# A change to a kernel

A Trainium2 kernel in Tile for eight cores. Each change is traced through the code before it is run; then its result is given, and at the end why.

## The inputs

From the reference program:

~~~python
kernel_name = 'mk_xattn_ffn_d1_seqx_r4_d2e700'
~~~

The reference program's inputs, by name, type and shape, before any split over the cores:

~~~text
x: bfloat16 [4, 512, 256]
ctx_1024: bfloat16 [4, 64, 256]
L0_xattn_Wq: bfloat16 [256, 256]
L0_xattn_bq: bfloat16 [256]
L0_xattn_Wk: bfloat16 [256, 256]
L0_xattn_bk: bfloat16 [256]
L0_xattn_Wv: bfloat16 [256, 256]
L0_xattn_bv: bfloat16 [256]
L0_xattn_We: bfloat16 [256, 256]
L0_xattn_be: bfloat16 [256]
L0_ffn_router_w: bfloat16 [256, 8]
L0_ffn_router_b: bfloat16 [8]
L0_ffn_expert_up: bfloat16 [8, 1024, 256]
L0_ffn_expert_down: bfloat16 [8, 256, 1024]
~~~

## The kernel

This version passes the check below.

~~~python
import contextlib
from concourse import mybir
from concourse import bass
from concourse.libnrt import PhysicalAddress, get_dma_mask_from_physical, logical_to_physical_core_id
ACT = mybir.ActivationFunctionType
ALU = mybir.AluOpType
AX = mybir.AxisListType
ET = mybir.EngineType
BF = mybir.dt.bfloat16
F32 = mybir.dt.float32
I32 = mybir.dt.int32
U32 = mybir.dt.uint32
def input_shard_spec():
    return {
        "x": (("core_a", "core_b"), "hbm", None),
        "ctx_1024": (("core_a", "core_b"), None, None),
        "L0_ffn_expert_up": (None, ("core_a", "core_b", "hbm"), None),
        "L0_ffn_expert_down": ("hbm", None, ("core_a", "core_b")),
    }
def kernel(tc, ins, outs):
    nc = tc.nc
    x = ins["x"]
    ctx = ins["ctx_1024"]
    pre = "L0_xattn_"
    out = outs[0]
    NE = 8
    with contextlib.ExitStack() as es:
        cp = es.enter_context(tc.sbuf_pool(name="consts", bufs=1))
        wp = es.enter_context(tc.sbuf_pool(name="weights", bufs=1))
        sp = es.enter_context(tc.sbuf_pool(name="work", bufs=1))
        hp = es.enter_context(tc.sbuf_pool(name="hid", bufs=5))
        pS = es.enter_context(tc.psum_pool(name="pS", bufs=2))
        pO = es.enter_context(tc.psum_pool(name="pO", bufs=1))
        pB = es.enter_context(tc.psum_pool(name="pB", bufs=2))
        es.enter_context(tc.manual_schedule(engines={ET.PE, ET.Activation, ET.DVE, ET.Pool, ET.SP}))
        def ps_s(shape, dt, name):
            return pS.tile(shape, dt, name=name, tag="s")
        def ps_o(i, shape, dt, name):
            return pO.tile(shape, dt, name=name, tag=f"o{i}")
        def ps_b(shape, dt, name):
            return pB.tile(shape, dt, name=name, tag="b")
        xt = sp.tile([128, 2, 256], BF, name="xt")
        ctx_sb = sp.tile([64, 256], BF, name="ctx_sb")
        wq = wp.tile([128, 2, 256], BF, name="wq")
        wk = wp.tile([128, 2, 256], BF, name="wk")
        wv = wp.tile([128, 2, 256], BF, name="wv")
        we = wp.tile([128, 2, 256], BF, name="we")
        rw = wp.tile([128, 2, 8], BF, name="rw")
        bqb = cp.tile([128, 256], BF, name="bqb")
        bkb = cp.tile([128, 256], BF, name="bkb")
        bvb = cp.tile([128, 256], BF, name="bvb")
        beb = cp.tile([128, 256], BF, name="beb")
        rbb = cp.tile([128, 8], BF, name="rbb")
        def wview(n):
            return ins[n][:, :].rearrange("(k p) d -> p k d", p=128)
        def bview(n, w):
            return ins[n][:].rearrange("(o d) -> o d", o=1).to_broadcast([128, w])
        nc.scalar.preload_act_table_set("natural_log_exp_and_others")
        up_nat = wp.tile([128, NE, 256], BF, name="up_nat")
        dn_nat = wp.tile([128, 2, 4, 256], BF, name="dn_nat")
        nc.sync.dma_start(out=xt[:], in_=x[0].rearrange("(t p) d -> p t d", p=128))
        nc.scalar.dma_start(out=ctx_sb[:], in_=ctx[0])
        nc.sync.dma_start(out=wq[:], in_=wview(pre + "Wq"))
        nc.scalar.dma_start(out=wk[:], in_=wview(pre + "Wk"))
        nc.sync.dma_start(out=bqb[:], in_=bview(pre + "bq", 256))
        nc.scalar.dma_start(out=bkb[:], in_=bview(pre + "bk", 256))
        nc.sync.dma_start(out=up_nat[:], in_=ins["L0_ffn_expert_up"][:, :, :].rearrange("e f d -> f e d"))
        nc.sync.dma_start(out=wv[:], in_=wview(pre + "Wv"))
        nc.sync.dma_start(out=bvb[:], in_=bview(pre + "bv", 256))
        for k in range(2):
            nc.sync.dma_start(out=dn_nat[:, k], in_=ins["L0_ffn_expert_down"][:, k * 128:(k + 1) * 128, :].rearrange("e p f -> p e f"))
        nc.sync.dma_start(out=rw[:], in_=ins["L0_ffn_router_w"][:, :].rearrange("(k p) e -> p k e", p=128))
        nc.sync.dma_start(out=rbb[:], in_=bview("L0_ffn_router_b", 8))
        nc.sync.dma_start(out=we[:], in_=wview(pre + "We"))
        nc.sync.dma_start(out=beb[:], in_=bview(pre + "be", 256))
        ident = cp.tile([128, 128], BF, name="ident")
        tri = cp.tile([128, 128], BF, name="tri")
        ones = cp.tile([128, 128], BF, name="ones")
        one0 = cp.tile([128, 256], BF, name="one0")
        zer = cp.tile([128, 512], BF, name="zer")
        mask = cp.tile([128, 8], BF, name="mask")
        sel = cp.tile([128, 4, 2, 64], BF, name="sel")
        iota256 = cp.tile([128, 256], BF, name="iota256")
        iota512 = cp.tile([128, 512], mybir.dt.int16, name="iota512")
        outTs = sp.tile([128, 2, 768], BF, name="outTs")
        o7 = sp.tile([128, 2, 256], BF, name="o7")
        iota8 = cp.tile([128, 4, 2], F32, name="iota8")
        eps = cp.tile([128, 1], F32, name="eps")
        zero8 = cp.tile([128, 8], F32, name="zero8")
        vbd = sp.tile([128, 8, 2, 17], BF, name="vbd")
        negm = sp.tile([128, 2, 2, 128], BF, name="negm")
        nc.vector.memset(eps[:], 1e-5)
        nc.vector.memset(one0[:], 0.0)
        nc.vector.memset(one0[0:1, :], 1.0)
        nc.vector.memset(vbd[:], 0.0)
        nc.vector.memset(vbd[0:64, :, 0, 16:17], 1.0)
        nc.vector.memset(vbd[64:128, :, 1, 16:17], 1.0)
        nc.vector.memset(negm[:], 0.0)
        nc.vector.memset(zero8[:], 0.0)
        nc.gpsimd.memset(ones[:], 1.0)
        nc.gpsimd.affine_select(out=ident[:], in_=ones[:], compare_op=ALU.is_equal, fill=0.0, base=0, pattern=[[-1, 128]], channel_multiplier=1)
        nc.gpsimd.memset(mask[:], 0.25)
        nc.gpsimd.affine_select(out=mask[:], in_=mask[:], compare_op=ALU.is_ge, fill=0.0, base=0, pattern=[[-16, 8]], channel_multiplier=1)
        nc.gpsimd.affine_select(out=mask[:], in_=mask[:], compare_op=ALU.is_ge, fill=0.0, base=15, pattern=[[16, 8]], channel_multiplier=-1)
        nc.gpsimd.memset(sel[:], 1.0)
        nc.gpsimd.affine_select(out=sel[:], in_=sel[:], compare_op=ALU.is_equal, fill=0.0, base=0, pattern=[[-2, 4], [-1, 2], [0, 64]], channel_multiplier=1)
        nc.gpsimd.affine_select(out=tri[:], in_=ones[:], compare_op=ALU.is_ge, fill=0.0, base=0, pattern=[[1, 128]], channel_multiplier=-1)
        nc.gpsimd.iota(iota8[:], pattern=[[1, 4], [4, 2]], base=0, channel_multiplier=0, allow_small_or_imprecise_dtypes=True)
        nc.gpsimd.iota(iota256[:], pattern=[[1, 256]], base=1, channel_multiplier=0, allow_small_or_imprecise_dtypes=True)
        every = sp.tile([128, 2, 8, 256], BF, name="every")
        up_own = [wp.tile([128, 2, 2, 128], BF, name=f"up_own{g}") for g in range(4)]
        dn_own = [wp.tile([128, 2, 256], BF, name=f"dn_own{g}") for g in range(4)]
        up_all = [wp.tile([128, 8, 512], BF, name=f"up_all{g}") for g in range(4)]
        dn_all = [wp.tile([128, 8, 512], BF, name=f"dn_all{g}") for g in range(4)]
        cc = es.enter_context(tc.collective(
            replica_groups=[list(range(8))], sems=10,
            shared_outs=[t_[:] for t_ in up_all] + [t_[:] for t_ in dn_all] + [every[:]]))
        sem_i = [0]
        def bcast(dst, src):
            cs = cc.sems[sem_i[0]]
            sem_i[0] += 1
            inc = cc.remote_dma_broadcast_einops(dst, src, remote_sem=cs, repeat="R p f -> S p R f")
            cc.wait_inc(cs, inc, acquire=[dst])
        w_ps = {}
        def up_tp(g, pool=ps_s):
            tp = pool([128, 2, 2, 128], BF, f"tp_up{g}")
            for k in range(2):
                for e in range(2):
                    nc.tensor.transpose(tp[:, k, e, :], up_nat[:, g + 4 * e, k * 128:(k + 1) * 128], ident[:])
            w_ps["u", g] = tp
        def up_send(g, ev=nc.scalar.copy):
            ev(up_own[g][:], w_ps["u", g][:])
            bcast(up_all[g][:], up_own[g][:].rearrange("p k e f -> p (k e f)"))
        def dn_tp(g, pool=ps_s):
            tp = pool([128, 2, 256], BF, f"tp_dn{g}")
            for fh in range(2):
                for k in range(2):
                    nc.tensor.transpose(tp[:, fh, k * 128:(k + 1) * 128], dn_nat[:, k, g, fh * 128:(fh + 1) * 128], ident[:])
            w_ps["d", g] = tp
        def dn_send(g, ev=nc.scalar.copy):
            ev(dn_own[g][:], w_ps["d", g][:])
            bcast(dn_all[g][:], dn_own[g][:].rearrange("p h d -> p (h d)"))
        def up_w(e, k, f):
            return up_all[e // 2][:, f, (k * 2 + e % 2) * 128:(k * 2 + e % 2 + 1) * 128]
        def dn_w(e, f, d):
            o_ = (f % 2) * 256 + d * 128
            return dn_all[e // 2][:, (f // 2) * 2 + e % 2, o_:o_ + 128]
        warm_ps = ps_o(1, [128, 512], F32, "warm")
        def warm(n):
            for r in range(n):
                nc.tensor.matmul(warm_ps[:, 0:128], ones[:], ones[:], start=True, stop=True)
        warm(19)
        ctxT = sp.tile([128, 2, 2, 64], BF, name="ctxT")
        tpc = ps_s([128, 2, 64], BF, "tp_ctx")
        for k in range(2):
            nc.tensor.transpose(tpc[:, k, :], ctx_sb[:, k * 128:(k + 1) * 128], ident[0:64, 0:64])
        nc.scalar.copy(ctxT[:], tpc[:].unsqueeze(2).to_broadcast([128, 2, 2, 64]))
        warm(8)
        def ln_stats(srcs, tag):
            st = sp.tile([128, 2, 6], F32, name=f"st_{tag}")
            mv = sp.tile([128, 2, 2], F32, name=f"mv_{tag}")
            rs = sp.tile([128, 2], F32, name=f"rs_{tag}")
            for t in range(2):
                nc.vector.bn_stats(out=st[:, t, :], in_=srcs[t])
                nc.vector.bn_aggr(out=mv[:, t, :], in_=st[:, t, :])
                nc.scalar.activation(rs[:, t:t + 1], mv[:, t, 1:2], ACT.Ln, bias=eps[:])
                nc.scalar.activation(rs[:, t:t + 1], rs[:, t:t + 1], ACT.Exp, scale=-0.5)
            return mv, rs
        xn = sp.tile([128, 2, 256], BF, name="xn")
        xnT = sp.tile([128, 2, 2, 128], BF, name="xnT")
        qT = sp.tile([128, 2, 2, 128], BF, name="qT")
        mv1, rs1 = ln_stats([xt[:, t, :] for t in range(2)], "a")
        kps = ps_s([128, 2, 64], F32, "kps")
        for m in range(2):
            for k in range(2):
                nc.tensor.matmul(kps[:, m, :], wk[:, k, m * 128:(m + 1) * 128], ctxT[:, k, 0, :], start=(m == 0 and k == 0), stop=False, skip_group_check=True)
        for t in range(2):
            nc.vector.tensor_scalar(out=xn[:, t, :], in0=xt[:, t, :], scalar1=mv1[:, t, 0:1], scalar2=rs1[:, t:t + 1], op0=ALU.subtract, op1=ALU.mult)
            tp = ps_b([128, 2, 128], BF, "tp_x")
            for k in range(2):
                nc.tensor.transpose(tp[:, k, :], xn[:, t, k * 128:(k + 1) * 128], ident[:])
            nc.scalar.copy(xnT[:, t], tp[:])
            if t == 1:
                for m in range(2):
                    nc.tensor.matmul(kps[:, m, :], bkb[:, m * 128:(m + 1) * 128], one0[:, 0:64], start=False, stop=True, skip_group_check=True)
        kbd = [sp.tile([128, 8, 64], BF, name=f"kbd{m}") for m in range(2)]
        for m in range(2):
            nc.vector.tensor_tensor(
                out=kbd[m][:], in0=kps[:, m, :].unsqueeze(1).to_broadcast([128, 8, 64]),
                in1=mask[:].unsqueeze(2).to_broadcast([128, 8, 64]), op=ALU.mult)
        qps = [ps_o(t, [128, 2, 128], F32, f"qps{t}") for t in range(2)]
        for t in range(2):
            for m in range(2):
                for k in range(2):
                    nc.tensor.matmul(qps[t][:, m, :], wq[:, k, m * 128:(m + 1) * 128], xnT[:, t, k, :], start=(m == 0 and k == 0), stop=False, skip_group_check=True)
            for m in range(2):
                nc.tensor.matmul(qps[t][:, m, :], bqb[:, m * 128:(m + 1) * 128], one0[:, 0:128], start=False, stop=True, skip_group_check=True)
            nc.scalar.copy(qT[:, :, t, :], qps[t][:])
        nmT = sp.tile([128, 2, 256], BF, name="nmT")
        STs = []
        def scores(g, t):
            S = ps_s([128, 8, 64], F32, f"S{g}{t}") if g == 0 else ps_o(t, [128, 8, 64], F32, f"S{g}{t}")
            nc.tensor.matmul(S[:].rearrange("p h s -> p (h s)"), qT[:, g, t, :], kbd[g][:].rearrange("p h s -> p (h s)"), start=True, stop=True)
            nc.vector.tensor_reduce(out=negm[:, t, g, 0:8], in_=S[:], axis=AX.X, op=ALU.max, negate=True)
        def st_first(g):
            ST = ps_b([128, 4, 256], F32, f"ST{g}")
            for jj in range(4):
                nc.tensor.matmul(ST[:, jj, :], kbd[g][:, 2 * jj:2 * jj + 2, :].rearrange("p h s -> p (h s)"),
                                 qT[:, g].rearrange("p t n -> p (t n)"), start=(jj % 2 == 0), stop=False, skip_group_check=True)
            STs.append(ST)
        def nm_transpose(g):
            tp = ps_s([128, 2, 128], BF, f"tp_m{g}")
            for t in range(2):
                nc.tensor.transpose(tp[:, t, :], negm[:, t, g, :], ident[:])
            if g == 0:
                nc.scalar.copy(nmT[:, g, :], tp[:].rearrange("p t n -> p (t n)"))
            else:
                nc.vector.tensor_copy(out=nmT[:, g, :], in_=tp[:].rearrange("p t n -> p (t n)"))
        eT = sp.tile([128, 8, 256], BF, name="eT")
        def st_second(g):
            for jj in range(4):
                nc.tensor.matmul(STs[g][:, jj, :], sel[:, jj].rearrange("p c s -> p (c s)"), nmT[:, g, :],
                                 start=False, stop=True, skip_group_check=True)
        def st_exp(g):
            for hf in range(2):
                nc.scalar.activation(eT[:, g * 4 + hf * 2:g * 4 + hf * 2 + 2, :], STs[g][:, hf * 2:hf * 2 + 2, :], ACT.Exp)
        scores(0, 0)
        up_tp(0, ps_b)
        up_send(0)
        scores(0, 1)
        scores(1, 0)
        scores(1, 1)
        vps = ps_b([128, 256], F32, "vps")
        for k in range(2):
            nc.tensor.matmul(vps[:], ctxT[:, k].rearrange("p c s -> p (c s)"), wv[:, k, :], start=(k == 0), stop=False)
        nc.tensor.matmul(vps[:], one0[:, 0:128], bvb[:], start=False, stop=True)
        for c in range(2):
            nc.scalar.copy(vbd[c * 64:(c + 1) * 64, :, c, 0:16],
                           vps[c * 64:(c + 1) * 64, :].rearrange("p (j c d) -> p j c d", c=2, d=16)[:, :, c, :])
        st_first(0)
        nm_transpose(0)
        dn_tp(0)
        st_second(0)
        dn_send(0)
        st_exp(0)
        st_first(1)
        nc.gpsimd.iota(iota512[:], pattern=[[1, 512]], base=0, channel_multiplier=0, allow_small_or_imprecise_dtypes=True)
        nc.gpsimd.memset(zer[:], 0.0)
        nc.gpsimd.memset(outTs[:, :, 0:512], 0.0)
        nc.gpsimd.memset(o7[:], 0.0)
        nm_transpose(1)
        up_tp(1)
        up_send(1, nc.vector.tensor_copy)
        st_second(1)
        st_exp(1)
        dn_tp(1)
        dn_send(1)
        csum = ps_s([128, 8], F32, "csum")
        for k in range(2):
            nc.tensor.matmul(csum[:], ones[:], rw[:, k, :], start=(k == 0), stop=(k == 1))
        rwc = sp.tile([128, 2, 8], F32, name="rwc")
        rwh = sp.tile([128, 2, 8], BF, name="rwh")
        rwl = sp.tile([128, 2, 8], BF, name="rwl")
        nc.vector.scalar_tensor_tensor(out=rwc[:], in0=csum[:].unsqueeze(1).to_broadcast([128, 2, 8]), scalar=-1.0 / 256.0, in1=rw[:], op0=ALU.mult, op1=ALU.add)
        nc.vector.tensor_copy(out=rwh[:], in_=rwc[:])
        nc.vector.tensor_tensor(out=rwl[:], in0=rwc[:], in1=rwh[:], op=ALU.subtract)
        x2l = sp.tile([128, 256], BF, name="x2l")
        x2 = sp.tile([128, 2, 256], F32, name="x2")
        x2b = sp.tile([128, 2, 256], BF, name="x2b")
        xn2 = sp.tile([128, 2, 256], BF, name="xn2")
        x2T = sp.tile([128, 2, 2, 128], BF, name="x2T")
        oTs = sp.tile([128, 2, 2, 128], BF, name="oTs")
        def attn_av(g, t):
            ops = ps_o(t, [128, 4, 2, 17], F32, f"ops{g}{t}")
            for jj in range(4):
                j = g * 4 + jj
                nc.tensor.matmul(ops[:, jj].rearrange("p c d -> p (c d)"), eT[:, j, t * 128:(t + 1) * 128],
                                 vbd[:, j].rearrange("p c d -> p (c d)"), start=(jj == 0), stop=True, skip_group_check=True)
            rc = sp.tile([128, 8], F32, name=f"rc{g}{t}")
            o = sp.tile([128, 8, 16], BF, name=f"o{g}{t}")
            opv = ops.rearrange("p j c d -> p (j c) d")
            nc.vector.reciprocal(rc[:], opv[:, :, 16])
            nc.vector.tensor_tensor(out=o[:], in0=opv[:, :, 0:16], in1=rc[:].unsqueeze(2).to_broadcast([128, 8, 16]), op=ALU.mult)
            return o
        def attn_ot(g, t, o):
            tp = ps_s([128, 128], BF, f"tp_o{g}{t}")
            nc.tensor.transpose(tp[:], o[:].rearrange("p h d -> p (h d)"), ident[:])
            if g == 0 or t == 1:
                nc.vector.tensor_copy(out=oTs[:, g, t, :], in_=tp[:])
            else:
                nc.scalar.copy(oTs[:, g, t, :], tp[:])
        def attn_we(g, t):
            nc.tensor.matmul(aps[t][:], oTs[:, g, t, :], we[:, g, :], start=False, stop=(g == 1), skip_group_check=True)
        o00 = attn_av(0, 0)
        o01 = attn_av(0, 1)
        attn_ot(0, 0, o00)
        attn_ot(0, 1, o01)
        aps = [None, None]
        def aps_init(t):
            aps[t] = ps_b([128, 256], F32, f"aps{t}")
            for r in range(2 * t):
                nc.tensor.matmul(aps[t][:], ones[:], one0[:], start=True, stop=True, skip_group_check=True)
            nc.tensor.matmul(aps[t][:], ident[:], xt[:, t, :], start=True, stop=False, skip_group_check=True)
            nc.tensor.matmul(aps[t][:], one0[:, 0:128], beb[:], start=False, stop=False, skip_group_check=True)
            attn_we(0, t)
        aps_init(0)
        o10 = attn_av(1, 0)
        o11 = attn_av(1, 1)
        aps_init(1)
        attn_ot(1, 0, o10)
        attn_ot(1, 1, o11)
        attn_we(1, 0)
        attn_we(1, 1)
        oT_ps = [None, None]
        def zero_oT(i):
            oT_ps[i] = ps_o(i, [128, 2, 256], F32, f"oT_ps{i}")
            nc.tensor.matmul(oT_ps[i][:].rearrange("p d n -> p (d n)"), zer[:, 0:128], zer[:], start=True, stop=True)
        def rezero(i, n):
            for r in range(n):
                nc.tensor.matmul(oT_ps[i][:, r % 2, :], zer[:, 0:128], zer[:, 0:256], start=True, stop=True)
        st2 = sp.tile([128, 2, 6], F32, name="st2")
        mv2 = sp.tile([128, 2, 2], F32, name="mv2")
        rs2 = sp.tile([128, 2], F32, name="rs2")
        zero_oT(1)
        rezero(1, 2)
        nc.vector.bn_stats(out=st2[:, 0, :], in_=aps[0][:])
        nc.scalar.copy(x2b[:, 1, :], aps[1][:])
        nc.scalar.copy(x2b[:, 0, :], aps[0][:])
        nc.vector.bn_aggr(out=mv2[:, 0, :], in_=st2[:, 0, :])
        nc.vector.bn_stats(out=st2[:, 1, :], in_=aps[1][:])
        nc.vector.bn_aggr(out=mv2[:, 1, :], in_=st2[:, 1, :])
        for t in range(2):
            nc.scalar.activation(rs2[:, t:t + 1], mv2[:, t, 1:2], ACT.Ln, bias=eps[:])
            nc.scalar.activation(rs2[:, t:t + 1], rs2[:, t:t + 1], ACT.Exp, scale=-0.5)
        for t in (1, 0):
            tp = ps_s([128, 2, 128], BF, "tp_x2")
            for k in range(2):
                nc.tensor.transpose(tp[:, k, :], x2b[:, t, k * 128:(k + 1) * 128], ident[:])
            nc.vector.tensor_copy(out=x2T[:, t], in_=tp[:])
        for t in range(2):
            nc.scalar.copy(x2[:, t, :], aps[t][:])
        nc.gpsimd.tensor_tensor(out=x2l[:], in0=x2[:, 1, :], in1=x2b[:, 1, :], op=ALU.subtract)
        def make_xn2(t):
            nc.vector.tensor_scalar(out=xn2[:, t, :], in0=x2b[:, t, :], scalar1=mv2[:, t, 0:1], scalar2=rs2[:, t:t + 1], op0=ALU.subtract, op1=ALU.mult)
        make_xn2(0)
        rezero(1, 4)
        lps = ps_s([128, 2, 8], F32, "lps")
        for t in range(2):
            for k in range(2):
                for w_ in (rwh, rwl):
                    nc.tensor.matmul(lps[:, t, :], x2T[:, t, k, :], w_[:, k, :], start=(t == 0 and k == 0 and w_ is rwh), stop=(k == 1 and w_ is rwl), skip_group_check=True)
        up_tp(2)
        up_send(2)
        lg = sp.tile([128, 2, 8], F32, name="lg")
        for t in range(2):
            nc.vector.scalar_tensor_tensor(out=lg[:, t, :], in0=lps[:, t, :], scalar=rs2[:, t:t + 1], in1=rbb[:], op0=ALU.mult, op1=ALU.add)
        mx = sp.tile([128, 2, 8], F32, name="mx")
        mi = sp.tile([128, 2, 8], U32, name="mi")
        for t in range(2):
            nc.vector.max(out=mx[:, t, :], in_=lg[:, t, :])
        for t in range(2):
            nc.vector.max_index(out=mi[:, t, :], in_max=mx[:, t, :], in_values=lg[:, t, :])
        nmx = sp.tile([128, 2], F32, name="nmx")
        nc.vector.tensor_scalar(out=nmx[:], in0=mx[:, :, 0], scalar1=-1.0, scalar2=None, op0=ALU.mult)
        rezero(1, 8)
        oh = sp.tile([128, 2, 2, 8], F32, name="oh")
        nc.vector.tensor_tensor(out=oh[:].rearrange("p t k e -> p t k e"),
                                in0=iota8[:].rearrange("p l h -> p (l h)").unsqueeze(1).unsqueeze(1).to_broadcast([128, 2, 2, 8]),
                                in1=mi[:, :, 0:2].unsqueeze(3).to_broadcast([128, 2, 2, 8]), op=ALU.is_equal)
        M = sp.tile([128, 2, 8], BF, name="M")
        nc.vector.tensor_tensor(out=M[:], in0=oh[:, :, 0, :], in1=oh[:, :, 1, :], op=ALU.add)
        make_xn2(1)
        ex = sp.tile([128, 2, 8], F32, name="ex")
        for t in range(2):
            nc.scalar.activation(ex[:, t, :], mx[:, t, :], ACT.Exp, bias=nmx[:, t:t + 1])
        nc.scalar.preload_act_table(ACT.Gelu)
        rps = ps_s([128, 3, 8], F32, "rps")
        nc.tensor.matmul(rps[:, 2, :], ones[:], M[:, 0, :], start=True, stop=False, skip_group_check=True)
        nc.tensor.matmul(rps[:, 2, :], ones[:], M[:, 1, :], start=False, stop=True, skip_group_check=True)
        nc.tensor.matmul(rps[:, 0, :], tri[:], M[:, 0, :], start=False, stop=True, skip_group_check=True)
        nc.tensor.matmul(rps[:, 1, :], tri[:], M[:, 1, :], start=False, stop=False, skip_group_check=True)
        nc.tensor.matmul(rps[:, 1, :], ones[:], M[:, 0, :], start=False, stop=True, skip_group_check=True)
        ci = sp.tile([128, 16], I32, name="ci")
        cnt, ofi = ci[:, 0:8], ci[:, 8:16]
        nc.vector.tensor_scalar(out=cnt, in0=rps[:, 2, :], scalar1=1.0, scalar2=None, op0=ALU.max)
        rk = sp.tile([128, 2, 8], F32, name="rk")
        nc.vector.tensor_tensor(out=rk[:], in0=rps[:, 0:2, :], in1=M[:], op=ALU.mult)
        P = sp.tile([128, 2, NE, 256], BF, name="P")
        tp_w = ps_o(0, [128, 2, 512], BF, "tp_w")
        dn_tp(2, lambda *a: tp_w[:, 0].rearrange("p (a b) -> p a b", a=2))
        up_tp(3, lambda *a: tp_w[:, 1].rearrange("p (a b c) -> p a b c", a=2, b=2))
        rezero(1, 2)
        def build_P(e, ts=(0, 1)):
            for t in ts:
                nc.vector.tensor_scalar(out=P[:, t, e, :], in0=iota256[:], scalar1=rk[:, t, e:e + 1], scalar2=None, op0=ALU.is_equal)
        build_P(0)
        why = "counts are at least 1 and at most 256 by construction"
        _, cnt_pe = nc.values_load_multi_w_load_instructions(ci[0:1, 0:8], engines=[ET.PE], min_val=1, max_val=256, skip_runtime_bounds_check_because=why)
        _, cnt_ac = nc.values_load_multi_w_load_instructions(ci[0:1, 0:8], engines=[ET.Activation], min_val=1, max_val=256, skip_runtime_bounds_check_because=why)
        incl = sp.tile([128, 8], F32, name="incl")
        offs = sp.tile([128, 8], F32, name="offs")
        cf = sp.tile([128, 8], F32, name="cf")
        dn_send(2, nc.vector.tensor_copy)
        nc.vector.tensor_copy(out=cf[:], in_=rps[:, 2, :])
        build_P(1)
        nc.vector.tensor_tensor_scan(out=incl[:], data0=cf[:], data1=zero8[:], initial=0.0, op0=ALU.add, op1=ALU.add)
        build_P(2)
        nc.vector.tensor_tensor(out=offs[:], in0=incl[:], in1=cf[:], op=ALU.subtract)
        nc.vector.memset(offs[:, NE - 1:NE], 512.0)
        sm = sp.tile([128, 2], F32, name="sm")
        wt = sp.tile([128, 2, 2], F32, name="wt")
        nc.vector.tensor_reduce(out=sm[:], in_=ex[:], axis=AX.X, op=ALU.add)
        nc.vector.tensor_copy(out=ofi, in_=offs[:])
        build_P(3, (0,))
        nc.vector.reciprocal(sm[:], sm[:])
        posm = sp.tile([128, 2, 8], F32, name="posm")
        nc.vector.scalar_tensor_tensor(out=posm[:], in0=rk[:], scalar=-1.0, in1=offs[:].unsqueeze(1).to_broadcast([128, 2, 8]), op0=ALU.add, op1=ALU.add)
        nc.vector.tensor_tensor(out=wt[:], in0=ex[:, :, 0:2], in1=sm[:].unsqueeze(2).to_broadcast([128, 2, 2]), op=ALU.mult)
        build_P(3, (1,))
        pos = sp.tile([128, 2, 2], F32, name="pos")
        pj = sp.tile([128, 2, 2, 8], F32, name="pj")
        nc.vector.tensor_tensor(out=pj[:], in0=oh[:], in1=posm[:].unsqueeze(2).to_broadcast([128, 2, 2, 8]), op=ALU.mult)
        build_P(4, (0,))
        nc.vector.tensor_reduce(out=pos[:], in_=pj[:], axis=AX.X, op=ALU.add)
        w7k = sp.tile([128, 2, 2], F32, name="w7k")
        w7 = sp.tile([128, 2], F32, name="w7")
        nc.vector.tensor_tensor(out=w7k[:], in0=wt[:], in1=oh[:, :, :, NE - 1], op=ALU.mult)
        build_P(4, (1,))
        nc.vector.tensor_reduce(out=w7[:], in_=w7k[:], axis=AX.X, op=ALU.add)
        why = why_off = "offsets are partial sums of counts that total 512"
        _, off_dv = nc.values_load_multi_w_load_instructions(ci[0:1, 8:16], engines=[ET.DVE], min_val=0, max_val=512, skip_runtime_bounds_check_because=why)
        off_ac = []
        dv7 = nc.vector.shape_register(0)
        def load_cnt_dv():
            _, cnt_dv = nc.values_load_multi_w_load_instructions(ci[0:1, 7:8], engines=[ET.DVE], min_val=1, max_val=256, skip_runtime_bounds_check_because="counts are at least 1 and at most 256 by construction")
            nc.vector.move_shape([dv7], [[(1, cnt_dv[0]), (256, 2)]])
        def load_off_ac():
            off_ac.extend(nc.values_load_multi_w_load_instructions(ci[0:1, 8:16], engines=[ET.Activation], min_val=0, max_val=512, skip_runtime_bounds_check_because=why_off)[1])
        Pw2 = sp.tile([128, 2, 2, 512], BF, name="Pw2")
        Pw = sp.tile([128, 2, 512], BF, name="Pw")
        Pw7 = sp.tile([128, 2, 256], BF, name="Pw7")
        PwT = sp.tile([128, 6, 256], BF, name="PwT")
        pe_sr, ac2, ac4 = {}, {}, {}
        xg, hid = {}, {}
        def gather(e):
            pe_sr[e] = nc.tensor.shape_register(e)
            nc.tensor.move_shape([pe_sr[e]], [[(1, cnt_pe[e])]])
            ac2[e] = nc.scalar.shape_register(2 * e)
            ac4[e] = nc.scalar.shape_register(2 * e + 1)
            nc.scalar.move_shape([ac2[e], ac4[e]], [[(1, cnt_ac[e]), (256, 2)], [(1, cnt_ac[e]), (256, 4)]])
            gps = ps_s([128, 2, 256], F32, "gps")
            for d in range(2):
                for t in range(2):
                    nc.tensor.matmul(gps[:, d, :].shape_from_register(pe_sr[e]), xn2[:, t, d * 128:(d + 1) * 128],
                                     P[:, t, e, :].shape_from_register(pe_sr[e]), start=(t == 0), stop=(t == 1))
            xg[e] = sp.tile([128, 2, 256], BF, name=f"xg{e}")
            nc.scalar.activation(xg[e][:].shape_from_register(ac2[e]), gps[:].shape_from_register(ac2[e]), ACT.Copy)
            hid[e] = hp.tile([128, 8, 256], BF, name="h")
        def up(e, hf):
            ups = ps_b([128, 4, 256], F32, "ups")
            for f4 in range(4):
                f = hf * 4 + f4
                for k in range(2):
                    nc.tensor.matmul(ups[:, f4, :].shape_from_register(pe_sr[e]), up_w(e, k, f),
                                     xg[e][:, k, :].shape_from_register(pe_sr[e]), start=(k == 0), stop=(k == 1))
            nc.scalar.activation(hid[e][:, hf * 4:hf * 4 + 4, :].shape_from_register(ac4[e]), ups[:].shape_from_register(ac4[e]), ACT.Gelu)
        def down(e, hf):
            o_ = oT_ps[e % 2]
            for d in range(2):
                for f in range(hf * 4, hf * 4 + 4):
                    nc.tensor.matmul(o_[:, d, :].shape_from_register(pe_sr[e]), dn_w(e, f, d),
                                     hid[e][:, f, :].shape_from_register(pe_sr[e]), start=(f == 0 and d == 0), stop=(f == 7), skip_group_check=True)
            if hf == 1:
                if e == NE - 1:
                    nc.vector.tensor_copy(out=o7[:].shape_from_register(dv7), in_=o_[:].shape_from_register(dv7))
                elif e % 2 == 0:
                    nc.vector.tensor_copy(out=outTs[:, :, bass.ds(off_dv[e], 256)], in_=o_[:])
                else:
                    nc.scalar.copy(outTs[:, :, bass.ds(off_ac[e], 256)], o_[:])
        def pw_build(t):
            for k in range(2):
                nc.vector.tensor_scalar(out=Pw2[:, t, k, :], in0=iota512[:], scalar1=pos[:, t, k:k + 1], scalar2=wt[:, t, k:k + 1], op0=ALU.is_equal, op1=ALU.mult)
            nc.vector.tensor_tensor(out=Pw[:, t, :], in0=Pw2[:, t, 0, :], in1=Pw2[:, t, 1, :], op=ALU.add)
        def pw7_build():
            for t in range(2):
                nc.vector.tensor_scalar(out=Pw7[:, t, :], in0=iota256[:], scalar1=rk[:, t, 7:8], scalar2=w7[:, t:t + 1], op0=ALU.is_equal, op1=ALU.mult)
        def pw_transpose(s2):
            tp = ps_s([128, 2, 256], BF, "tp_p")
            for s in range(2):
                for t in range(2):
                    nc.tensor.transpose(tp[:, s, t * 128:(t + 1) * 128], Pw[:, t, (s2 * 2 + s) * 128:(s2 * 2 + s + 1) * 128], ident[:])
            nc.vector.tensor_copy(out=PwT[:, s2 * 2:s2 * 2 + 2, :], in_=tp[:])
        def pw7_transpose():
            tp = ps_s([128, 2, 256], BF, "tp_p7")
            for s in range(2):
                for t in range(2):
                    nc.tensor.transpose(tp[:, s, t * 128:(t + 1) * 128], Pw7[:, t, s * 128:(s + 1) * 128], ident[:])
            nc.vector.tensor_copy(out=PwT[:, 4:6, :], in_=tp[:])
        gather(0)
        up_send(3)
        up(0, 0)
        gather(1)
        up(0, 1)
        zero_oT(0)
        load_off_ac()
        gather(2)
        for e in range(NE - 2):
            up(e + 1, 0)
            down(e, 0)
            up(e + 1, 1)
            down(e, 1)
            if e + 5 < NE:
                build_P(e + 5)
            if e + 3 < NE:
                gather(e + 3)
            if e == 0:
                dn_tp(3)
                dn_send(3, nc.vector.tensor_copy)
            if e in (1, 2):
                pw_build(e - 1)
            if e == 3:
                pw7_build()
            if e in (4, 5):
                pw_transpose(e - 4)
        load_cnt_dv()
        up(7, 0)
        pw7_transpose()
        down(6, 0)
        down(6, 1)
        up(7, 1)
        down(7, 0)
        oS = sp.tile([128, 6, 256], BF, name="oS")
        yps = [ps_b([128, 256], F32, f"yps{t}") for t in (1, 0)][::-1]
        nc.tensor.matmul(yps[1][:], ident[:], x2b[:, 1, :], start=True, stop=False)
        nc.tensor.matmul(yps[1][:], ident[:], x2l[:], start=False, stop=False)
        yo = sp.tile([128, 2, 256], BF, name="yo")
        def combine(s, t):
            nc.tensor.matmul(yps[t][:], PwT[:, s, t * 128:(t + 1) * 128], oS[:, s, :], start=(s == 0 and t == 0), stop=(s == 5))
        for s2 in range(2):
            tp = ps_s([128, 2, 256], BF, "tp_s")
            for s in range(2):
                for d in range(2):
                    nc.tensor.transpose(tp[:, s, d * 128:(d + 1) * 128], outTs[:, d, (s2 * 2 + s) * 128:(s2 * 2 + s + 1) * 128], ident[:])
            if s2 == 0:
                nc.vector.tensor_copy(out=oS[:, 0:2, :], in_=tp[:])
            else:
                nc.scalar.copy(oS[:, 2:4, :], tp[:])
        down(7, 1)
        for s in range(4):
            combine(s, 0)
        tp7 = [ps_o(s, [128, 256], BF, f"tp_7{s}") for s in range(2)]
        for s in range(2):
            for d in range(2):
                nc.tensor.transpose(tp7[s][:, d * 128:(d + 1) * 128], o7[:, d, s * 128:(s + 1) * 128], ident[:])
        nc.vector.tensor_copy(out=oS[:, 4, :], in_=tp7[0][:])
        nc.scalar.copy(oS[:, 5, :], tp7[1][:])
        for s in range(4):
            combine(s, 1)
        for t in range(2):
            combine(4, t)
            combine(5, t)
        nc.vector.tensor_tensor(out=yo[:, 0, :], in0=yps[0][:], in1=x2[:, 0, :], op=ALU.add)
        nc.scalar.copy(yo[:, 1, :], yps[1][:])
        of = out[:, :, :].rearrange("b l d -> (b l) d").rearrange("(r t p) d -> t p r d", r=8, p=128)
        for arm in tc.SwitchCoreId([ET.Pool, ET.SP], n=256):
            rank = arm.logical % 8
            phys = [logical_to_physical_core_id(arm.logical - rank + r, arm.node_id_4, trn_type="TRN2") for r in range(8)]
            masks = [get_dma_mask_from_physical(p_, phys[0]) for p_ in phys]
            dst = PhysicalAddress.from_phys(phys[0])
            for t in range(2):
                cc.remote_dma(every[:, t, rank], yo[:, t, :], remote_sem=cc.sems[8 + t],
                              pid=dst.pnc, routing_id=dst.rid, dma_engine_mask=masks[rank])
                if rank == 0:
                    cc.wait_inc(cc.sems[8 + t], sum(m.bit_count() for m in masks), acquire=[every[:, t]])
            if rank == 0:
                for t in range(2):
                    nc.sync.dma_start(out=of[t], in_=every[:, t])
~~~

## The check

Each version is built for the chip and then run in the instruction-level simulator with its race detector on. The run must end, and the outputs must be finite and agree with the reference within bounds. A version can fail by a data race, a semaphore race, a deadlock, NaN or inf, wrong values, a read of memory that it has not written, or a refusal by the build. The simulator fills memory that was never written with NaN and refuses most reads of bytes that still belong to an earlier tile. Tile gives a tile its slot at its first write; tiles of one tag take their slots in the order in which the code first writes them, while other ready work may be reordered; a deadlock over slots is found when the kernel is built. The race detector takes semaphore waits and drains, with what follows from them, as order. Queue order serves between TensorE's matmuls and transposes, except in the row-tile case below; on another engine it does not order a compute instruction's write after an earlier compute instruction's read, whatever the distance. It also counts as data races, when nothing orders them, two engines on one PSUM bank and 32-partition quadrant, reads included; two matmuls from different row tiles of one tiling mode into one bank and quadrant; and two Pool instructions in which different Q7 cores both read or both write the same 16 partitions, the cores being counted from each operand's start partition. A wait on an engine's compute instruction covers its earlier compute instructions. Most reads of SBUF or PSUM bytes last written under another tensor's name are refused, padding included.

## Change 1, to the kernel above

~~~diff
--- before.py
+++ after.py
@@ -46,39 +46,40 @@
         wv = wp.tile([128, 2, 256], BF, name="wv")
         we = wp.tile([128, 2, 256], BF, name="we")
         rw = wp.tile([128, 2, 8], BF, name="rw")
-        bqb = cp.tile([128, 256], BF, name="bqb")
-        bkb = cp.tile([128, 256], BF, name="bkb")
-        bvb = cp.tile([128, 256], BF, name="bvb")
-        beb = cp.tile([128, 256], BF, name="beb")
+        bqr = cp.tile([1, 256], BF, name="bqr")
+        bkr = cp.tile([1, 256], BF, name="bkr")
+        bvr = cp.tile([1, 256], BF, name="bvr")
+        ber = cp.tile([1, 256], BF, name="ber")
         rbb = cp.tile([128, 8], BF, name="rbb")
         def wview(n):
             return ins[n][:, :].rearrange("(k p) d -> p k d", p=128)
+        def rview(n):
+            return ins[n][:].rearrange("(o d) -> o d", o=1)
         def bview(n, w):
             return ins[n][:].rearrange("(o d) -> o d", o=1).to_broadcast([128, w])
-        nc.scalar.preload_act_table_set("natural_log_exp_and_others")
         up_nat = wp.tile([128, NE, 256], BF, name="up_nat")
         dn_nat = wp.tile([128, 2, 4, 256], BF, name="dn_nat")
         nc.sync.dma_start(out=xt[:], in_=x[0].rearrange("(t p) d -> p t d", p=128))
         nc.scalar.dma_start(out=ctx_sb[:], in_=ctx[0])
+        nc.scalar.preload_act_table_set("natural_log_exp_and_others")
         nc.sync.dma_start(out=wq[:], in_=wview(pre + "Wq"))
         nc.scalar.dma_start(out=wk[:], in_=wview(pre + "Wk"))
-        nc.sync.dma_start(out=bqb[:], in_=bview(pre + "bq", 256))
-        nc.scalar.dma_start(out=bkb[:], in_=bview(pre + "bk", 256))
+        nc.sync.dma_start(out=bqr[:], in_=rview(pre + "bq"))
+        nc.scalar.dma_start(out=bkr[:], in_=rview(pre + "bk"))
         nc.sync.dma_start(out=up_nat[:], in_=ins["L0_ffn_expert_up"][:, :, :].rearrange("e f d -> f e d"))
         nc.sync.dma_start(out=wv[:], in_=wview(pre + "Wv"))
-        nc.sync.dma_start(out=bvb[:], in_=bview(pre + "bv", 256))
+        nc.sync.dma_start(out=bvr[:], in_=rview(pre + "bv"))
         for k in range(2):
             nc.sync.dma_start(out=dn_nat[:, k], in_=ins["L0_ffn_expert_down"][:, k * 128:(k + 1) * 128, :].rearrange("e p f -> p e f"))
         nc.sync.dma_start(out=rw[:], in_=ins["L0_ffn_router_w"][:, :].rearrange("(k p) e -> p k e", p=128))
         nc.sync.dma_start(out=rbb[:], in_=bview("L0_ffn_router_b", 8))
         nc.sync.dma_start(out=we[:], in_=wview(pre + "We"))
-        nc.sync.dma_start(out=beb[:], in_=bview(pre + "be", 256))
+        nc.sync.dma_start(out=ber[:], in_=rview(pre + "be"))
         ident = cp.tile([128, 128], BF, name="ident")
         tri = cp.tile([128, 128], BF, name="tri")
         ones = cp.tile([128, 128], BF, name="ones")
-        one0 = cp.tile([128, 256], BF, name="one0")
         zer = cp.tile([128, 512], BF, name="zer")
-        mask = cp.tile([128, 8], BF, name="mask")
+        mask = cp.tile([128, 8, 64], BF, name="mask")
         sel = cp.tile([128, 4, 2, 64], BF, name="sel")
         iota256 = cp.tile([128, 256], BF, name="iota256")
         iota512 = cp.tile([128, 512], mybir.dt.int16, name="iota512")
@@ -90,8 +91,6 @@
         vbd = sp.tile([128, 8, 2, 17], BF, name="vbd")
         negm = sp.tile([128, 2, 2, 128], BF, name="negm")
         nc.vector.memset(eps[:], 1e-5)
-        nc.vector.memset(one0[:], 0.0)
-        nc.vector.memset(one0[0:1, :], 1.0)
         nc.vector.memset(vbd[:], 0.0)
         nc.vector.memset(vbd[0:64, :, 0, 16:17], 1.0)
         nc.vector.memset(vbd[64:128, :, 1, 16:17], 1.0)
@@ -100,13 +99,8 @@
         nc.gpsimd.memset(ones[:], 1.0)
         nc.gpsimd.affine_select(out=ident[:], in_=ones[:], compare_op=ALU.is_equal, fill=0.0, base=0, pattern=[[-1, 128]], channel_multiplier=1)
         nc.gpsimd.memset(mask[:], 0.25)
-        nc.gpsimd.affine_select(out=mask[:], in_=mask[:], compare_op=ALU.is_ge, fill=0.0, base=0, pattern=[[-16, 8]], channel_multiplier=1)
-        nc.gpsimd.affine_select(out=mask[:], in_=mask[:], compare_op=ALU.is_ge, fill=0.0, base=15, pattern=[[16, 8]], channel_multiplier=-1)
-        nc.gpsimd.memset(sel[:], 1.0)
-        nc.gpsimd.affine_select(out=sel[:], in_=sel[:], compare_op=ALU.is_equal, fill=0.0, base=0, pattern=[[-2, 4], [-1, 2], [0, 64]], channel_multiplier=1)
-        nc.gpsimd.affine_select(out=tri[:], in_=ones[:], compare_op=ALU.is_ge, fill=0.0, base=0, pattern=[[1, 128]], channel_multiplier=-1)
-        nc.gpsimd.iota(iota8[:], pattern=[[1, 4], [4, 2]], base=0, channel_multiplier=0, allow_small_or_imprecise_dtypes=True)
-        nc.gpsimd.iota(iota256[:], pattern=[[1, 256]], base=1, channel_multiplier=0, allow_small_or_imprecise_dtypes=True)
+        nc.gpsimd.affine_select(out=mask[:], in_=mask[:], compare_op=ALU.is_ge, fill=0.0, base=0, pattern=[[-16, 8], [0, 64]], channel_multiplier=1)
+        nc.gpsimd.affine_select(out=mask[:], in_=mask[:], compare_op=ALU.is_ge, fill=0.0, base=15, pattern=[[16, 8], [0, 64]], channel_multiplier=-1)
         every = sp.tile([128, 2, 8, 256], BF, name="every")
         up_own = [wp.tile([128, 2, 2, 128], BF, name=f"up_own{g}") for g in range(4)]
         dn_own = [wp.tile([128, 2, 256], BF, name=f"dn_own{g}") for g in range(4)]
@@ -149,52 +143,57 @@
         def warm(n):
             for r in range(n):
                 nc.tensor.matmul(warm_ps[:, 0:128], ones[:], ones[:], start=True, stop=True)
-        warm(19)
+        warm(22)
+        xn = sp.tile([128, 2, 256], BF, name="xn")
+        xnT = sp.tile([128, 2, 2, 128], BF, name="xnT")
+        qT = sp.tile([128, 2, 2, 128], BF, name="qT")
+        st1 = sp.tile([128, 2, 6], F32, name="st1")
+        mv1 = sp.tile([128, 2, 2], F32, name="mv1")
+        rs1 = sp.tile([128, 2], F32, name="rs1")
+        for t in range(2):
+            nc.vector.bn_stats(out=st1[:, t, :], in_=xt[:, t, :])
+            nc.vector.bn_aggr(out=mv1[:, t, :], in_=st1[:, t, :])
+            nc.gpsimd.tensor_scalar(out=rs1[:, t:t + 1], in0=mv1[:, t, 1:2], scalar1=1e-5, scalar2=-0.5, op0=ALU.add, op1=ALU.pow)
+            nc.vector.tensor_scalar(out=xn[:, t, :], in0=xt[:, t, :], scalar1=mv1[:, t, 0:1], scalar2=rs1[:, t:t + 1], op0=ALU.subtract, op1=ALU.mult)
+        nc.gpsimd.memset(sel[:], 1.0)
+        nc.gpsimd.affine_select(out=sel[:], in_=sel[:], compare_op=ALU.is_equal, fill=0.0, base=0, pattern=[[-2, 4], [-1, 2], [0, 64]], channel_multiplier=1)
+        nc.gpsimd.affine_select(out=tri[:], in_=ones[:], compare_op=ALU.is_ge, fill=0.0, base=0, pattern=[[1, 128]], channel_multiplier=-1)
+        nc.gpsimd.iota(iota8[:], pattern=[[1, 4], [4, 2]], base=0, channel_multiplier=0, allow_small_or_imprecise_dtypes=True)
+        nc.gpsimd.iota(iota256[:], pattern=[[1, 256]], base=1, channel_multiplier=0, allow_small_or_imprecise_dtypes=True)
         ctxT = sp.tile([128, 2, 2, 64], BF, name="ctxT")
         tpc = ps_s([128, 2, 64], BF, "tp_ctx")
         for k in range(2):
             nc.tensor.transpose(tpc[:, k, :], ctx_sb[:, k * 128:(k + 1) * 128], ident[0:64, 0:64])
         nc.scalar.copy(ctxT[:], tpc[:].unsqueeze(2).to_broadcast([128, 2, 2, 64]))
-        warm(8)
-        def ln_stats(srcs, tag):
-            st = sp.tile([128, 2, 6], F32, name=f"st_{tag}")
-            mv = sp.tile([128, 2, 2], F32, name=f"mv_{tag}")
-            rs = sp.tile([128, 2], F32, name=f"rs_{tag}")
-            for t in range(2):
-                nc.vector.bn_stats(out=st[:, t, :], in_=srcs[t])
-                nc.vector.bn_aggr(out=mv[:, t, :], in_=st[:, t, :])
-                nc.scalar.activation(rs[:, t:t + 1], mv[:, t, 1:2], ACT.Ln, bias=eps[:])
-                nc.scalar.activation(rs[:, t:t + 1], rs[:, t:t + 1], ACT.Exp, scale=-0.5)
-            return mv, rs
-        xn = sp.tile([128, 2, 256], BF, name="xn")
-        xnT = sp.tile([128, 2, 2, 128], BF, name="xnT")
-        qT = sp.tile([128, 2, 2, 128], BF, name="qT")
-        mv1, rs1 = ln_stats([xt[:, t, :] for t in range(2)], "a")
+        warm(3)
+        for t in range(2):
+            tp = ps_b([128, 2, 128], BF, "tp_x")
+            for k in range(2):
+                nc.tensor.transpose(tp[:, k, :], xn[:, t, k * 128:(k + 1) * 128], ident[:])
+            nc.scalar.copy(xnT[:, t], tp[:])
+            warm(2)
         kps = ps_s([128, 2, 64], F32, "kps")
         for m in range(2):
             for k in range(2):
                 nc.tensor.matmul(kps[:, m, :], wk[:, k, m * 128:(m + 1) * 128], ctxT[:, k, 0, :], start=(m == 0 and k == 0), stop=False, skip_group_check=True)
-        for t in range(2):
-            nc.vector.tensor_scalar(out=xn[:, t, :], in0=xt[:, t, :], scalar1=mv1[:, t, 0:1], scalar2=rs1[:, t:t + 1], op0=ALU.subtract, op1=ALU.mult)
-            tp = ps_b([128, 2, 128], BF, "tp_x")
-            for k in range(2):
-                nc.tensor.transpose(tp[:, k, :], xn[:, t, k * 128:(k + 1) * 128], ident[:])
-            nc.scalar.copy(xnT[:, t], tp[:])
-            if t == 1:
-                for m in range(2):
-                    nc.tensor.matmul(kps[:, m, :], bkb[:, m * 128:(m + 1) * 128], one0[:, 0:64], start=False, stop=True, skip_group_check=True)
-        kbd = [sp.tile([128, 8, 64], BF, name=f"kbd{m}") for m in range(2)]
-        for m in range(2):
-            nc.vector.tensor_tensor(
-                out=kbd[m][:], in0=kps[:, m, :].unsqueeze(1).to_broadcast([128, 8, 64]),
-                in1=mask[:].unsqueeze(2).to_broadcast([128, 8, 64]), op=ALU.mult)
         qps = [ps_o(t, [128, 2, 128], F32, f"qps{t}") for t in range(2)]
-        for t in range(2):
+        def q_main(t):
             for m in range(2):
                 for k in range(2):
                     nc.tensor.matmul(qps[t][:, m, :], wq[:, k, m * 128:(m + 1) * 128], xnT[:, t, k, :], start=(m == 0 and k == 0), stop=False, skip_group_check=True)
+        q_main(0)
+        for m in range(2):
+            nc.tensor.matmul(kps[:, m, :], bkr[0:1, m * 128:(m + 1) * 128], ones[0:1, 0:64], start=False, stop=True, skip_group_check=True)
+        ksb = sp.tile([128, 2, 64], BF, name="ksb")
+        nc.vector.tensor_copy(out=ksb[:], in_=kps[:])
+        kbd = [sp.tile([128, 8, 64], BF, name=f"kbd{m}") for m in range(2)]
+        for m in range(2):
+            nc.vector.tensor_tensor(out=kbd[m][:], in0=ksb[:, m, :].unsqueeze(1).to_broadcast([128, 8, 64]), in1=mask[:], op=ALU.mult)
+        for t in range(2):
+            if t == 1:
+                q_main(1)
             for m in range(2):
-                nc.tensor.matmul(qps[t][:, m, :], bqb[:, m * 128:(m + 1) * 128], one0[:, 0:128], start=False, stop=True, skip_group_check=True)
+                nc.tensor.matmul(qps[t][:, m, :], bqr[0:1, m * 128:(m + 1) * 128], ones[0:1, 0:128], start=False, stop=True, skip_group_check=True)
             nc.scalar.copy(qT[:, :, t, :], qps[t][:])
         nmT = sp.tile([128, 2, 256], BF, name="nmT")
         STs = []
@@ -233,7 +232,7 @@
         vps = ps_b([128, 256], F32, "vps")
         for k in range(2):
             nc.tensor.matmul(vps[:], ctxT[:, k].rearrange("p c s -> p (c s)"), wv[:, k, :], start=(k == 0), stop=False)
-        nc.tensor.matmul(vps[:], one0[:, 0:128], bvb[:], start=False, stop=True)
+        nc.tensor.matmul(vps[:], ones[0:1, 0:128], bvr[0:1, :], start=False, stop=True)
         for c in range(2):
             nc.scalar.copy(vbd[c * 64:(c + 1) * 64, :, c, 0:16],
                            vps[c * 64:(c + 1) * 64, :].rearrange("p (j c d) -> p j c d", c=2, d=16)[:, :, c, :])
@@ -249,12 +248,6 @@
         nc.gpsimd.memset(outTs[:, :, 0:512], 0.0)
         nc.gpsimd.memset(o7[:], 0.0)
         nm_transpose(1)
-        up_tp(1)
-        up_send(1, nc.vector.tensor_copy)
-        st_second(1)
-        st_exp(1)
-        dn_tp(1)
-        dn_send(1)
         csum = ps_s([128, 8], F32, "csum")
         for k in range(2):
             nc.tensor.matmul(csum[:], ones[:], rw[:, k, :], start=(k == 0), stop=(k == 1))
@@ -264,6 +257,12 @@
         nc.vector.scalar_tensor_tensor(out=rwc[:], in0=csum[:].unsqueeze(1).to_broadcast([128, 2, 8]), scalar=-1.0 / 256.0, in1=rw[:], op0=ALU.mult, op1=ALU.add)
         nc.vector.tensor_copy(out=rwh[:], in_=rwc[:])
         nc.vector.tensor_tensor(out=rwl[:], in0=rwc[:], in1=rwh[:], op=ALU.subtract)
+        up_tp(1)
+        up_send(1, nc.vector.tensor_copy)
+        st_second(1)
+        st_exp(1)
+        dn_tp(1)
+        dn_send(1)
         x2l = sp.tile([128, 256], BF, name="x2l")
         x2 = sp.tile([128, 2, 256], F32, name="x2")
         x2b = sp.tile([128, 2, 256], BF, name="x2b")
@@ -299,9 +298,9 @@
         def aps_init(t):
             aps[t] = ps_b([128, 256], F32, f"aps{t}")
             for r in range(2 * t):
-                nc.tensor.matmul(aps[t][:], ones[:], one0[:], start=True, stop=True, skip_group_check=True)
+                nc.tensor.matmul(aps[t][:], ones[:], zer[:, 0:256], start=True, stop=True, skip_group_check=True)
             nc.tensor.matmul(aps[t][:], ident[:], xt[:, t, :], start=True, stop=False, skip_group_check=True)
-            nc.tensor.matmul(aps[t][:], one0[:, 0:128], beb[:], start=False, stop=False, skip_group_check=True)
+            nc.tensor.matmul(aps[t][:], ones[0:1, 0:128], ber[0:1, :], start=False, stop=False, skip_group_check=True)
             attn_we(0, t)
         aps_init(0)
         o10 = attn_av(1, 0)
~~~

### Trace

1. Hunks in order.
 - Tiles `bqb/bkb/bvb/beb` [128,256] become `bqr/bkr/bvr/ber` [1,256], loaded through `rview`. The table preload moves behind the ctx DMA on the scalar queue. `one0` goes; `mask` grows to [128,8,64].
 - The two `one0` memsets go. Mask selects get `[0, 64]`. `sel`, `tri`, `iota8`, `iota256` move later on Pool.
 - Front end: `warm(22)`, then `st1/mv1/rs1`, with `rs1` from a Pool `pow`. `tp_x` now precedes `kps`. `q_main(0)` runs before the k bias. `ksb` is new. Bias matmuls have K=1.
 - `vps` bias has K=1.
 - `csum/rwc/rwh/rwl` move ahead of `up_tp(1)` (tag s order).
 - `aps_init` uses `zer` and a K=1 bias.

2. Names. Readers of `one0` were the k, q and v biases and two lines of `aps_init`; all five are replaced. `bqb`, `bkb`, `bvb` and `beb` had one reader each, all replaced. `ln_stats` had one caller; the second layer norm is written inline with `eps`, whose memset stays. No dangling name remains.

3. Bias loads. `rview` gives a [1,256] DRAM view into a [1,256] tile: shapes agree, bf16 to bf16, so there is no cast on the SP or ACT queues. Only partition 0 is written. Readers are `bqr[0:1, ...]`, `bkr[0:1, ...]`, `bvr[0:1, :]` and `ber[0:1, :]`, all within partition 0. No unwritten row is named.

4. K=1 arithmetic. Key bias: lhsT `bkr[0:1, m*128:(m+1)*128]` is [1,128], rhs `ones[0:1, 0:64]` is [1,64], output [128,64] equals b[m*128+p]. The old product was a row of ones against 128 bias rows with only row 0 nonzero in `one0`: same value. For v, `ones[0:1, 0:128]` with `bvr[0:1, :]` gives [128,256], b per column; `ber` likewise. Values are unchanged.

5. Does a K=1 matmul beside K=128 matmuls in one bank clash across row tiles? The conflict described by the Trainium skill's PSUM page is between different row tiles of one tiling mode. All K=1 operands start at partition 0, so they share the first row tile; the K=128 matmuls use the whole array. No two different row tiles of one mode write `kps`, `qps`, `vps` or `aps`. Queue order therefore serves.

6. Accumulate bits. `kps`: `start=(m == 0 and k == 0)` clears its bank; m=1, k=0 finds clear bits and overwrites, k=1 adds. Then `q_main(0)` writes `qps[0]` in tag o0, another bank, so its start leaves `kps` bits alone. The k bias then adds with `start=False`. For t=0 the q bias adds to `qps[0]`; for t=1 `q_main(1)` starts `qps[1]` before its bias. `vps` and `aps` keep one start each. Sums are complete.

7. Tag o1: `warm_ps` is written by `warm(22)`, `warm(3)` and twice `warm(2)`. The last of these precedes `q_main(1)`, the first write of `qps[1]`, which is also on TensorE. Although `qps` tiles are created together, the slot is taken at first write. Could a warm matmul come after `qps[1]`? None is left after the `tp_x` loop.

8. Layer norm. DVE: stats t=0, aggregate, then `tensor_scalar` waits for Pool; then t=1. Pool: ones, ident, mask, pow t=0, pow t=1, then sel onward. Pow t=0 needs only DVE's t=0 aggregate, which precedes DVE's wait; pow t=1 needs the t=1 aggregate, which DVE reaches after pow t=0. No cycle. Value: `(var + 1e-5) ** -0.5`, what Ln then Exp at scale -0.5 produced. The operands are SBUF fp32 [128,1], so Pool's lack of PSUM access is not touched. Whether the builder takes `ALU.pow` on Pool, the Trainium skill does not say; the enum name is all that is printed.

9. Pool overlap. The pow reads and writes from partition 0 over 128 partitions, so each core stays on its own 16. The mask selects are in place on the same partitions. `ident`, `sel` and `tri` likewise start at 0. No different core meets the same group.

10. Mask. Pattern `[[-16, 8], [0, 64]]`, multiplier 1: p − 16h ≥ 0; second: 15 + 16h − p ≥ 0. So p=37 keeps only h=2, for all 64 columns. This equals the old broadcast. The `ksb` copy rounds k to bf16 first; multiplying by 0.25 is a power-of-two scaling, so `kbd` agrees with rounding 0.25k once. `kbd` operands are three [128,8,64] patterns, both inputs at partition 0.

11. Front-end waits. PE: tpc, tp_x0, tp_x1, kps, q_main(0), k bias, q bias. ACT: ctxT, xnT0, xnT1, qT0, qT1. DVE: xn0, xn1, ksb, kbd. Each waits only on something earlier elsewhere. Tag s: tpc first slot, kps second, S00 after the ctxT copy, S01 after the ksb copy. Tag b: tp_x, tp_x, tp_up0, vps, ST0, ST1, unchanged.

12. The moved csum. Tag s from here: tp_m0, tp_dn0, tp_m1, csum, tp_up1, tp_dn1. csum needs tp_dn0's copy on ACT (`dn_send(0)`), issued before `st_exp(0)`. tp_up1 needs the DVE nmT copy. tp_dn1 needs csum's reader `rwc`, which DVE runs before the `up_send(1)` copy. DVE order nmT, rwc, rwh, rwl, up_own1 matches PE order tp_m1, csum, tp_up1. No cycle. rw arrives by an SP DMA that waits on none of this. The broadcasts still go up0, dn0, up1, dn1, so `sem_i` takes 0 to 3 as before.

13. `zer` in `aps_init(1)`: its Pool memset stands before `nm_transpose(1)`, earlier in the code, so Tile tracks the write. The product is zero and the next matmul, `start=True`, overwrites it. `iota8` and `sel` are read in the routing and in `st_second(0)`, both later than their moved writers.

14. Remaining points. The ACT preload still precedes every Exp and Ln. SBUF grows by under 1 KiB (mask +1008 bytes, ksb +256, one0 −512); growth is small. PSUM stays at s 2, o 2, b 4 banks.

15. Weighing. No fault was found. The riskiest new access is Pool's `rs1` pow between two DVE instructions, closed by the order `bn_aggr`, `gpsimd.tensor_scalar`, `vector.tensor_scalar` on tracked tiles; what stays open is the builder's view of `pow` on Pool and of K=1 operands. The forecast is a pass, with a build refusal as the main alternative.

Verdict before the run: it passes the check (chance of passing: 85 in 100).

### Result

The version was refused by the build.

~~~text
AssertionError: tensor_scalar on nc.gpsimd: op0=add and op1=pow must each be one of bypass, add, subtract, mult, max, min, is_equal, is_gt, is_ge, is_le, is_lt, the Pool engine's TENSOR_SCALAR op set (neuron-cc: NCC_IXCG966 "Instruction engine check failed (Pool)"; a bit-vector op pair is a Vector-engine-only form there, NCC_IBIR766). not_equal and the bit-vector ops run on nc.vector.tensor_scalar; divide, pow, mod and abs_max on neither engine's tensor_scalar
~~~

## Trying a fix

The message refuses a Pool `tensor_scalar` with op0=add and op1=pow: pow is outside the listed Pool TENSOR_SCALAR op set. Only one printed line has that pair, the `nc.gpsimd.tensor_scalar` that writes `rs1[:, t:t + 1]` from `mv1[:, t, 1:2]` with 1e-5 and -0.5. Change 1 put it in place of the Ln and Exp of `ln_stats`; step 8 had left the builder's view of it open. The message also places pow on neither engine's tensor_scalar, so moving the line to `nc.vector` would be refused too. A repair has to supply (var + 1e-5) to the power -0.5 per row from accepted instructions. ScalarE's Ln with bias `eps`, then Exp with scale -0.5, do it as they do for `rs2`, from the preloaded `natural_log_exp_and_others` set.

~~~diff
--- before.py
+++ after.py
@@ -154,5 +154,6 @@
             nc.vector.bn_stats(out=st1[:, t, :], in_=xt[:, t, :])
             nc.vector.bn_aggr(out=mv1[:, t, :], in_=st1[:, t, :])
-            nc.gpsimd.tensor_scalar(out=rs1[:, t:t + 1], in0=mv1[:, t, 1:2], scalar1=1e-5, scalar2=-0.5, op0=ALU.add, op1=ALU.pow)
+            nc.scalar.activation(rs1[:, t:t + 1], mv1[:, t, 1:2], ACT.Ln, bias=eps[:])
+            nc.scalar.activation(rs1[:, t:t + 1], rs1[:, t:t + 1], ACT.Exp, scale=-0.5)
             nc.vector.tensor_scalar(out=xn[:, t, :], in0=xt[:, t, :], scalar1=mv1[:, t, 0:1], scalar2=rs1[:, t:t + 1], op0=ALU.subtract, op1=ALU.mult)
         nc.gpsimd.memset(sel[:], 1.0)
~~~

No pow is left, and both activations already stand in the passing kernel with the same operands. `eps` is written earlier on DVE. ScalarE now runs both pairs before the `ctxT` copy; each pair waits only for its own `bn_aggr`, and DVE reaches the second after the first Exp, so no cycle forms. The remaining risk is a second fault that the refusal hid, in the one-row bias matmuls, the wider mask or the moved `csum`; the trace found none there. Chance of passing: 88 in 100.

The patched version passed the check.

The run confirms that the refusal is gone and that the patched version passes the check; it was not run on a chip. The patch cures the fault: the illegal instruction is replaced by two accepted ones that compute the same quantity, up to rounding and the accuracy of the activation tables. It gives up one part of the change, the inverse square root on Pool, so ScalarE again waits for both `bn_aggr` results, now ahead of the `ctxT` copy. The other hunks passed together, and no run tested one of them alone.

## Why change 1 failed

The rule is the build's own: each of `op0` and `op1` of a Pool `tensor_scalar` must be an operation that the engine has in that instruction. Shapes, memory and order play no part. Before the change these lines were protected because `ln_stats` took the inverse square root on ScalarE as exp(-0.5 * ln(var + 1e-5)), with functions of the table set loaded at the start.

On a chip. The build refuses this version, so no program exists and nothing reaches a chip.

The trace in hindsight. Step 8 reached the right line and saw that "the enum name is all that is printed" for `ALU.pow` on Pool, then moved on. Step 15 repeated the point as open and kept a build refusal only as the alternative to a pass at 85 in 100. The order and the arithmetic around the line were checked, but whether the engine has the operation was left open. One remark in step 6 is false without bearing on the result: `aps` does not keep one start each, since `aps_init(1)` issues two zero matmuls with `start=True` before the real first one, as step 13 sees.

The printed code gave a warning. The earlier kernel spent two ScalarE activations per 128-row half on this inverse square root, and its `nc.gpsimd` lines are `memset`, `affine_select`, `iota` and one `tensor_tensor` subtract; no `ALU.pow` stood anywhere. The changed line was the only Pool `tensor_scalar`, which made it the least supported line in the diff. The patched version returns to the two activations.

Step 14's bound stands: before padding, +1008 for `mask`, +256 for `ksb` and -512 for `one0` make +752 bytes per partition, and the bias tiles save nothing, since a [1,256] tile still reserves its 512 bytes on every partition.

To carry over. When a change moves arithmetic to Pool's `tensor_scalar`, check `op0` and `op1` each against the set that the message lists; `pow` is in neither Pool's nor VectorE's `tensor_scalar`, so an inverse square root needs another form, such as Ln then Exp on ScalarE.
